# A change to a kernel

A Trainium2 kernel in Tile for eight cores. Each change is traced through the code before it is run; then its result is given, and at the end why.

## The inputs

From the reference program:

~~~python
kernel_name = 'mk_metaformer_d1_conv_nchw128_661d36'
_drawn_inputs = setup_float32
def setup_float32(seed: int = 0):
    np.random.seed(seed)
    _w = jnp.asarray
    def _rec_inputs():
        import jax
        import jax.numpy as jnp
        _gk = jax.random.key(0)
        x = 7.22e-05 + 1 * jax.random.normal(jax.random.fold_in(_gk, 1), (16, 128, 64, 64), jnp.float32)
        return x
    x = _rec_inputs()
    def _L0_conv_setup():
        import jax, jax.numpy as jnp
        import numpy as np
        from jax import lax
        DN = ('NCHW', 'OIHW', 'NCHW')
        key = jax.random.key(0)
        k1, k2, k3 = jax.random.split(key, 3)
        B, C, H, W = (16, 128, 64, 64)
        hid, ker = (128, 3)
        x = jax.random.normal(k1, (B, C, H, W), dtype=jnp.float32)
        W_is = jax.random.normal(k2, (4 * hid, C, 1, ker), dtype=jnp.float32) * 0.02
        b_is = jnp.zeros((4 * hid,), dtype=jnp.float32)
        W_ss = jax.random.normal(k3, (4 * hid, hid, 1, ker), dtype=jnp.float32) * 0.02
        b_ss = jnp.zeros((4 * hid,), dtype=jnp.float32)
        return {'x': x, 'W_is': W_is, 'b_is': b_is, 'W_ss': W_ss, 'b_ss': b_ss}
    _L0_conv_all = _L0_conv_setup()
    _L0_conv_in = {k: v for k, v in _L0_conv_all.items() if k in ('W_is', 'b_is', 'W_ss', 'b_ss', )}
    del _L0_conv_all
    def _L0_ffn_setup():
        import jax, jax.numpy as jnp
        import numpy as np
        BN_EPS = 1e-05
        key = jax.random.key(0)
        k1, k2, k3 = jax.random.split(key, 3)
        B, T, I, H = (64, 2048, 128, 128)
        x = jax.random.normal(k1, (B, T, I), dtype=jnp.float32)
        W = jax.random.normal(k2, (H, I), dtype=jnp.float32) * (1.0 / np.sqrt(I))
        V = jnp.linalg.qr(jax.random.normal(k3, (H, H), dtype=jnp.float32))[0]
        gamma = jnp.ones((H,), dtype=jnp.float32)
        beta = jnp.zeros((H,), dtype=jnp.float32)
        return {'x': x, 'W': W, 'V': V, 'gamma': gamma, 'beta': beta}
    _L0_ffn_all = _L0_ffn_setup()
    _L0_ffn_in = {k: v for k, v in _L0_ffn_all.items() if k in ('W', 'V', 'gamma', 'beta', )}
    del _L0_ffn_all
    return {
        "x": x,
        "L0_conv_W_is": _L0_conv_in["W_is"],
        "L0_conv_b_is": _L0_conv_in["b_is"],
        "L0_conv_W_ss": _L0_conv_in["W_ss"],
        "L0_conv_b_ss": _L0_conv_in["b_ss"],
        "L0_ffn_W": _L0_ffn_in["W"],
        "L0_ffn_V": _L0_ffn_in["V"],
        "L0_ffn_gamma": _L0_ffn_in["gamma"],
        "L0_ffn_beta": _L0_ffn_in["beta"],
    }
def setup_float32(seed=0):
    import zlib
    import numpy as np
    out = dict(_drawn_inputs(seed))
    spreads = {'L0_conv_b_is': (0.0, 0.1),
     'L0_conv_b_ss': (0.0, 0.1),
     'L0_ffn_gamma': (1.0, 0.551),
     'L0_ffn_beta': (0.0, 0.41)}
    factors = {'L0_conv_W_ss': 4.143}
    for name, (base, spread) in spreads.items():
        noise = np.random.default_rng([zlib.crc32(name.encode()), seed]).standard_normal(out[name].shape)
        drawn = base * np.exp(spread * noise) if base else spread * noise
        out[name] = jnp.asarray(drawn.astype(out[name].dtype))
    for name, factor in factors.items():
        out[name] = (out[name] * factor).astype(out[name].dtype)
    return out
def setup_inputs():
    return {k: jnp.asarray(v).astype(jnp.bfloat16) for k, v in setup_float32(0).items()}
~~~

## The kernel

This version passes the check below.

~~~python
import concourse.bass as bass
from concourse import mybir
from concourse.libnrt import PhysicalAddress, get_dma_mask_from_physical, logical_to_physical_core_id
from concourse.masks import make_identity
BF = mybir.dt.bfloat16
F32 = mybir.dt.float32
ALU = mybir.AluOpType
ACTF = mybir.ActivationFunctionType
ET = mybir.EngineType
NB = 2
HR, WC = 64, 64
NT = HR * WC
HP = 68
XP = 66
WARM = 6
L = 8
ST = 1024
SC = ST // L
STREAMS = [(b, t0) for b in range(NB) for t0 in range(0, NT, ST)]
PIECES = [(0, 0, 1024), (0, 1024, 1024), (0, 2048, 2048), (1, 0, 2048), (1, 2048, 2048)]
def input_shard_spec():
    return {"x": (("core_a", "core_b", "hbm"), None, None, None)}
def kernel(tc, ins, outs):
    nc = tc.nc
    x_d = ins["x"].rearrange("b c h w -> c b (h w)")
    out_d = outs[0].rearrange("b c h w -> b c (h w)")
    pid = nc.partition_id()
    with (
        tc.sbuf_pool(name="const", bufs=1) as cp,
        tc.sbuf_pool(name="big", bufs=1) as bp,
        tc.sbuf_pool(name="work", bufs=2) as wp,
        tc.psum_pool(name="ps", bufs=1) as pp,
        tc.tile_pool(name="dram", bufs=2, space=bass.MemoryType.DRAM) as dp,
    ):
        X = bp.tile([128, NB, NT], BF, name="X")
        XY = bp.tile([128, NB, HR, XP], BF, name="XY")
        H = bp.tile([128, NB, HR, HP], BF, name="H")
        TH = bp.tile([128, NB, NT + WARM], BF, name="TH")
        GA = bp.tile([128, 7, NB * NT], BF, name="GA")
        Yv = XY[:].rearrange("p b h w -> p (b h w)")
        def load_x(eng, b, lo, hi):
            eng.dma_start(out=X[:, b, lo:hi], in_=x_d[:, b, lo:hi])
        wis = GA[:, 0, 0:1536].rearrange("p (g c k) -> p g c k", g=4, k=3)
        wss = GA[:, 0, 1536:3072].rearrange("p (g c k) -> p g c k", g=4, k=3)
        wis_d = ins["L0_conv_W_is"].rearrange("(g o) c u k -> o g (c u) k", g=4)
        wss_d = ins["L0_conv_W_ss"].rearrange("(g o) c u k -> o g (c u) k", g=4)
        bias2 = cp.tile([128, 2, 4], BF, name="bias2")
        wv = cp.tile([128, 2, 128], BF, name="wv")
        gb = cp.tile([128, 2], BF, name="gb")
        load_x(nc.sync, 0, 0, 512)
        nc.scalar.dma_start(out=wis, in_=wis_d)
        load_x(nc.sync, 1, 0, 512)
        nc.scalar.dma_start(out=wss, in_=wss_d)
        nc.sync.dma_start(out=bias2[:, 0, :], in_=ins["L0_conv_b_is"].rearrange("(g o) -> o g", g=4))
        nc.sync.dma_start(out=bias2[:, 1, :], in_=ins["L0_conv_b_ss"].rearrange("(g o) -> o g", g=4))
        for b in range(NB):
            load_x(nc.sync, b, 512, 1536)
        for b in range(NB):
            load_x(nc.sync, b, 1536, 4096)
        nc.sync.dma_start(out=wv[:, 0, :], in_=ins["L0_ffn_W"][:, :])
        nc.sync.dma_start(out=wv[:, 1, :], in_=ins["L0_ffn_V"][:, :])
        nc.sync.dma_start(out=gb[:, 0:1], in_=ins["L0_ffn_gamma"].rearrange("(o u) -> o u", u=1))
        nc.sync.dma_start(out=gb[:, 1:2], in_=ins["L0_ffn_beta"].rearrange("(o u) -> o u", u=1))
        warm = cp.tile([128, 1], F32, name="warm")
        nc.vector.memset(warm[:], 0.0)
        nc.scalar.activation(warm[:], warm[:], ACTF.Sigmoid)
        ident = cp.tile([128, 128], BF, name="ident")
        make_identity(nc, ident[:])
        cen = cp.tile([128, 128], BF, name="cen")
        nc.vector.tensor_scalar(out=cen[:], in0=ident[:], scalar1=1.0 / 128, scalar2=None, op0=ALU.subtract)
        nident = cp.tile([128, 128], BF, name="nident")
        nc.vector.tensor_scalar(out=nident[:], in0=ident[:], scalar1=-1.0, scalar2=None, op0=ALU.mult)
        onec = cp.tile([128, 1], BF, name="onec")
        nc.vector.memset(onec[:], 1.0 / 128)
        mhalf = cp.tile([128, 8], F32, name="mhalf")
        nc.vector.memset(mhalf[:], -0.5)
        bm = cp.tile([128, 4, 128], BF, name="bm")
        nc.vector.memset(bm[:], 0.0)
        nc.vector.memset(XY[:, :, :, 0:2], 0.0)
        nc.vector.memset(XY[96:128, :, 0:8, 2:66], 1.0)
        nc.gpsimd.memset(H[:, :, :, 0:2], 0.0)
        nc.gpsimd.memset(H[:, :, :, 66:68], 0.0)
        ones = cp.tile([1, 512], BF, name="ones")
        nc.vector.memset(ones[:], 1.0)
        for b in range(NB):
            nc.sync.dma_start(out=XY[127:128, b, 8:64, 2:66],
                              in_=ones[:, 0:64].rearrange("p (a w) -> p a w", a=1).to_broadcast([1, 56, 64]))
        for b in range(NB):
            nc.sync.dma_start(out=TH[127:128, b, WARM:].rearrange("p (a w) -> p a w", w=512),
                              in_=ones[:].rearrange("p (a w) -> p a w", a=1).to_broadcast([1, 8, 512]))
        nc.vector.tensor_tensor(out=bm[:, :, 127], in0=bias2[:, 0, :], in1=bias2[:, 1, :], op=ALU.add)
        wT = cp.tile([128, 4, 5, 128], BF, name="wT")
        ptag = ["o0", "g0", "o1", "g1", "a0", "a1"]
        def bank(tag, shape, dt=F32):
            return pp.tile(shape, dt, name=tag)
        def prep_is(g):
            pt = bank(ptag[g % 2], [128, 2, 128])
            for k in range(2):
                nc.tensor.matmul(pt[:, k], wis[:, g, :, k], ident[:], start=(k == 0), stop=False)
                nc.tensor.matmul(pt[:, k], wis[:, g, 127:128, k].to_broadcast([128, 128]), nident[:],
                                 start=False, stop=False)
            nc.tensor.matmul(pt[:, 1], bm[:, g, :], ident[:], start=False, stop=True)
            nc.vector.tensor_copy(out=wT[:, g, 0:2], in_=pt[:])
        def prep_ss(g):
            pt = bank(ptag[2 + g % 2], [128, 8, 128], BF)
            for k in range(3):
                nc.tensor.transpose(pt[:, k, :], wss[:, g, :, k], ident[:])
            nc.scalar.copy(wT[:, g, 2:5], pt[:, 0:3, :])
        def ln_fast(src, dst, eps, n, parts, dtag, rtag):
            q = n // 128
            d = bank(dtag, [128, n])
            nc.tensor.matmul(d[:], cen[:], src, start=True, stop=True)
            sq = wp.tile([128, n], BF, name="sq")
            nc.scalar.activation(sq[:], d[:], ACTF.Square)
            rows = (lambda t: t[0:parts].rearrange("p (a w) -> p a w", w=64)) if len(dst.shape) == 3 else (lambda t: t[0:parts])
            nc.scalar.copy(dst, rows(d[:]))
            v = bank("E", [128, q])
            for j in range(q):
                nc.tensor.matmul(v[:, j:j + 1], sq[:, j * 128:(j + 1) * 128], onec[:], start=True, stop=True)
            ve = wp.tile([128, q], F32, name="vef")
            r = wp.tile([128, q], BF, name="rf")
            nc.vector.tensor_scalar(out=ve[:], in0=v[:], scalar1=eps, scalar2=None, op0=ALU.add)
            nc.gpsimd.tensor_tensor(out=r[:], in0=ve[:], in1=mhalf[:, 0:q], op=ALU.pow)
            rb = bank(rtag, [128, n])
            for j in range(q):
                nc.tensor.matmul(rb[:, j * 128:(j + 1) * 128], r[:, j:j + 1].to_broadcast([128, 128]), ident[:],
                                 start=True, stop=True)
            nc.vector.tensor_tensor(out=dst, in0=dst, in1=rows(rb[:]), op=ALU.mult)
        def xcols(b, r0, nr):
            return X[:, b, r0 * 64:(r0 + nr) * 64]
        def thcols(b, r0, nr):
            return TH[:, b, WARM + r0 * 64:WARM + (r0 + nr) * 64]
        bns = cp.tile([128, 32, 6], F32, name="bns")
        nbn = [0]
        def tok_add(b, r0, nr):
            blk = xcols(b, r0, nr).rearrange("p (a w) -> p a w", w=64)
            nc.gpsimd.tensor_tensor(out=blk, in0=blk, in1=H[:, b, r0:r0 + nr, 2:66], op=ALU.add)
        from collections import defaultdict
        jobs = defaultdict(list)
        def at(step, slot, fn):
            jobs[(step, slot)].append(fn)
        def run(step, slot):
            for fn in jobs.pop((step, slot), []):
                fn()
        def plan_unit(st, kind, s, q, b, r0):
            box = {}
            def f_cen():
                box["d"] = bank("D", [128, 256])
                nc.tensor.matmul(box["d"][:], cen[:], xcols(b, r0, 4), start=True, stop=True)
            def f_sq():
                box["sq"] = wp.tile([128, 256], BF, name="sq")
                nc.scalar.activation(box["sq"][:], box["d"][:], ACTF.Square)
            def f_cp():
                if kind == "x":
                    nc.scalar.copy(XY[0:127, b, r0:r0 + 4, 2:66], box["d"][0:127].rearrange("p (a w) -> p a w", w=64))
                else:
                    nc.scalar.copy(thcols(b, r0, 4)[0:127], box["d"][0:127])
            def f_v():
                box["v"] = bank("E", [128, 2])
                for j in range(2):
                    nc.tensor.matmul(box["v"][:, j:j + 1], box["sq"][:, j * 128:(j + 1) * 128], onec[:],
                                     start=True, stop=True)
            def f_eps():
                if q == 0:
                    st["ve"] = wp.tile([128, 8], F32, name="ve")
                nc.vector.tensor_scalar(out=st["ve"][:, 2 * q:2 * q + 2], in0=box["v"][:],
                                        scalar1=1e-6 if kind == "x" else 1e-5, scalar2=None, op0=ALU.add)
            at(s, "pe1", f_cen)
            at(s, "act1", f_sq)
            at(s, "act2", f_cp)
            at(s + 1, "pe1", f_v)
            at(s + 1, "dve1", f_eps)
        def plan_batch(kind, s, units):
            st = {}
            for q, (b, r0) in enumerate(units):
                plan_unit(st, kind, s + q, q, b, r0)
            n = 2 * len(units)
            def f_pow():
                st["r"] = wp.tile([128, 8], BF, name="r")
                nc.gpsimd.tensor_tensor(out=st["r"][:, 0:n], in0=st["ve"][:, 0:n], in1=mhalf[:, 0:n], op=ALU.pow)
            def f_rt():
                st["rt"] = bank("E", [8, 128])
                nc.tensor.matmul(st["rt"][0:n, :], st["r"][:, 0:n], ident[:], start=True, stop=True)
            def f_rc():
                st["rs"] = wp.tile([8, 128], BF, name="rs")
                nc.scalar.copy(st["rs"][0:n, :], st["rt"][0:n, :])
                st["rd"] = dp.tile([8, 128], BF, name="rd")
                nc.sync.dma_start(out=st["rd"][0:n, :], in_=st["rs"][0:n, :])
                st["rb"] = wp.tile([128, 1024], BF, name="rb")
                nc.sync.dma_start(out=st["rb"][:, 0:n * 128],
                                  in_=st["rd"][0:n, :].rearrange("q t -> (q t)").partition_broadcast(128))
            def f_mul(q, b, r0):
                if kind == "x":
                    blk = XY[0:127, b, r0:r0 + 4, 2:66]
                    rr = st["rb"][0:127, q * 256:(q + 1) * 256].rearrange("p (a w) -> p a w", w=64)
                else:
                    blk = thcols(b, r0, 4)[0:127]
                    rr = st["rb"][0:127, q * 256:(q + 1) * 256]
                nc.gpsimd.tensor_tensor(out=blk, in0=blk, in1=rr, op=ALU.mult)
            e = s + len(units)
            at(e, "pool", f_pow)
            late = 1 if kind == "t" else 0
            at(e + 2 + late, "pe2", f_rt)
            at(e + 2 + late, "act2", f_rc)
            for q, (b, r0) in enumerate(units):
                at(e + 4 + late + q // 2, "pool", lambda q=q, b=b, r0=r0: f_mul(q, b, r0))
            return e + 7
        def plan_wx(s, b, r0, n=4):
            box = {}
            def f_wx():
                box["w"] = bank("E", [128, n * 64])
                nc.tensor.matmul(box["w"][:], wvT[:, 0, :], thcols(b, r0, n), start=True, stop=True)
            def f_bn():
                nc.vector.bn_stats(out=bns[:, nbn[0], :], in_=box["w"][:])
                nbn[0] += 1
            at(s, "pe2", f_wx)
            at(s, "dve2", f_bn)
        cst = [None] * NB
        gates = [None] * NB
        def lstm_is(b, s):
            A = bank(f"a{b}", [128, 2, 64])
            G = bank(f"g{b}", [128, 64])
            O = bank(f"o{b}", [128, 64])
            gates[b] = (A, G, O)
            for g, ap, first, last in ((0, A[:, 0], 1, 0), (1, A[:, 1], 0, 1), (3, G[:], 1, 1), (2, O[:], 1, 1)):
                nc.tensor.matmul(ap, wT[:, g, 1, :], XY[:, b, s, 2:66], start=bool(first), stop=False)
                nc.tensor.matmul(ap, wT[:, g, 0, :], XY[:, b, s, 1:65], start=False, stop=bool(s == 0 and last))
        def lstm_ss(b, s):
            if s == 0:
                return
            A, G, O = gates[b]
            for g, ap, last in ((0, A[:, 0], 0), (1, A[:, 1], 1), (3, G[:], 1), (2, O[:], 1)):
                for k in range(3):
                    nc.tensor.matmul(ap, wT[:, g, 2 + k, :], H[:, b, s - 1, 1 + k:65 + k],
                                     start=False, stop=bool(k == 2 and last))
        live = [dict() for _ in range(NB)]
        def act_ifg(b):
            A, G, O = gates[b]
            m = live[b]
            m["sif"] = wp.tile([128, 2, 64], BF, name=f"sif{b}")
            m["gg"] = wp.tile([128, 64], BF, name=f"gg{b}")
            nc.scalar.activation(m["sif"][:], A[:], ACTF.Sigmoid)
            nc.scalar.activation(m["gg"][:], G[:], ACTF.Tanh)
        def act_o(b):
            m = live[b]
            m["oo"] = wp.tile([128, 64], BF, name=f"oo{b}")
            nc.scalar.activation(m["oo"][:], gates[b][2][:], ACTF.Sigmoid)
        def dve_fi(b, s):
            m = live[b]
            m["ig"] = wp.tile([128, 64], BF, name=f"ig{b}")
            if s:
                m["fc"] = wp.tile([128, 64], F32, name=f"fc{b}")
                nc.vector.tensor_tensor(out=m["fc"][:], in0=m["sif"][:, 1], in1=cst[b][:], op=ALU.mult)
            nc.vector.tensor_tensor(out=m["ig"][:], in0=m["sif"][:, 0], in1=m["gg"][:], op=ALU.mult)
        def dve_add(b, s):
            m = live[b]
            c = wp.tile([128, 64], F32, name=f"c{b}")
            if s:
                nc.vector.tensor_tensor(out=c[:], in0=m["fc"][:], in1=m["ig"][:], op=ALU.add)
            else:
                nc.vector.tensor_copy(out=c[:], in_=m["ig"][:])
            cst[b] = c
        def act_c(b):
            live[b]["th"] = wp.tile([128, 64], BF, name=f"th{b}")
            nc.scalar.activation(live[b]["th"][:], cst[b][:], ACTF.Tanh)
        def dve_h(b, s):
            nc.vector.tensor_tensor(out=H[:, b, s, 2:66], in0=live[b]["oo"][:], in1=live[b]["th"][:], op=ALU.mult)
        for b in range(NB):
            ln_fast(xcols(b, 0, 4), XY[0:127, b, 0:4, 2:66], 1e-6, 256, 127, ("a0", "a1")[b], ("D", "D")[b])
        for g in range(4):
            prep_is(g)
        for g in range(4):
            prep_ss(g)
        for b in range(NB):
            ln_fast(xcols(b, 4, 4), XY[0:127, b, 4:8, 2:66], 1e-6, 256, 127, ("a0", "a1")[b], ("D", "D")[b])
        wvT = cp.tile([128, 2, 128], BF, name="wvT")
        wbox = {}
        wn = cp.tile([128, 1], BF, name="wn")
        bmw = cp.tile([128, 128], BF, name="bmw")
        y0 = cp.tile([128, NB, NT // L], BF, name="y0")
        TAGS = ["a0", "g0", "o0", "a1", "g1", "o1", "D", "E"]
        def prep_w():
            wbox["p"] = bank("E", [128, 2, 128])
            nc.tensor.matmul(wbox["p"][:, 0], wv[:, 0, :], ident[:], start=True, stop=False)
            nc.tensor.matmul(wbox["p"][:, 0], wv[:, 0, 127:128].to_broadcast([128, 128]), nident[:],
                             start=False, stop=False)
            nc.tensor.matmul(wbox["p"][:, 1], wv[:, 1, :], ident[:], start=False, stop=True)
        def prep_wc():
            nc.vector.tensor_scalar(out=wn[:], in0=wv[:, 0, 127:128], scalar1=-1.0, scalar2=None, op0=ALU.mult)
            nc.gpsimd.memset(bmw[:], 0.0)
            nc.gpsimd.memset(y0[:], 0.5)
            for b in range(NB):
                nc.gpsimd.memset(TH[:, b, 0:WARM], 0.0)
            nc.vector.tensor_copy(out=wvT[:], in_=wbox["p"][:])
        def batch_units(k):
            return [(0, 8 * k), (1, 8 * k), (0, 8 * k + 4), (1, 8 * k + 4)]
        plan_batch("x", 0, [(0, 8), (1, 8), (0, 12), (1, 12)])
        for k in range(2, 8):
            plan_batch("x", 8 * (k - 1) - 4, batch_units(k))
        at(8, "pe2", prep_w)
        at(8, "dve2", prep_wc)
        for k in range(7):
            for j, (b, r0) in enumerate(batch_units(k)):
                at(8 * k + 4 + 4 * (j // 2), "pool", lambda b=b, r0=r0: tok_add(b, r0, 4))
            e = plan_batch("t", 8 * (k + 1), batch_units(k))
            for j, (b, r0) in enumerate(batch_units(k)):
                plan_wx(e + j, b, r0)
        ORDER = {ET.PE, ET.Activation, ET.DVE}
        with tc.manual_schedule(engines=ORDER):
            lstm_is(0, 0)
            lstm_is(1, 0)
            for s in range(HR):
                lstm_ss(0, s)
                act_ifg(0)
                act_o(0)
                run(s, "pe1")
                run(s, "act1")
                dve_fi(0, s)
                dve_add(0, s)
                run(s, "dve1")
                lstm_ss(1, s)
                act_ifg(1)
                act_c(0)
                act_o(1)
                dve_fi(1, s)
                dve_h(0, s)
                if s + 1 < HR:
                    lstm_is(0, s + 1) if False else None
                dve_add(1, s)
                old = list(gates)
                if s + 1 < HR:
                    lstm_is(0, s + 1)
                run(s, "pe2")
                run(s, "act2")
                run(s, "dve2")
                gates_b1 = old[1]
                if s + 1 < HR:
                    lstm_is(1, s + 1)
                act_c(1)
                dve_h(1, s)
                run(s, "pool")
        slots = ["pe1", "act1", "dve1", "pe2", "act2", "dve2", "pool"]
        left = sorted(jobs, key=lambda k: (k[0], slots.index(k[1])))
        for key in left:
            run(*key)
        for b in range(NB):
            tok_add(b, 56, 8)
            ln_fast(xcols(b, 56, 8), thcols(b, 56, 8)[0:127], 1e-5, 512, 127, ("a0", "a1")[b], ("g0", "g1")[b])
            wx = bank(("o0", "o1")[b], [128, 512])
            nc.tensor.matmul(wx[:], wvT[:, 0, :], thcols(b, 56, 8), start=True, stop=True)
            for hf in range(2):
                nc.vector.bn_stats(out=bns[:, nbn[0], :], in_=wx[:, hf * 256:(hf + 1) * 256])
                nbn[0] += 1
        mv = cp.tile([128, 3], F32, name="mv")
        nc.vector.memset(mv[:, 0:1], 1.0)
        nc.vector.bn_aggr(out=mv[:, 1:3], in_=bns[:].rearrange("p a b -> p (a b)"))
        allmv = cp.tile([128, 8, 3], F32, name="allmv")
        with tc.collective(replica_groups=[list(range(8))], shared_outs=[allmv[:], GA[:]], sems=1 + len(PIECES)) as cc:
            inc = cc.remote_dma_broadcast_einops(allmv[:], mv[:], remote_sem=cc.sems[0], repeat="R p c -> S p R c")
            cc.wait_inc(cc.sems[0], inc, acquire=[allmv[:]])
            tot = cp.tile([128, 2], F32, name="tot")
            nc.vector.bn_aggr(out=tot[:], in_=allmv[:].rearrange("p r c -> p (r c)"))
            rstd = cp.tile([128, 1], F32, name="rstd")
            ve = cp.tile([128, 1], F32, name="vetot")
            nc.vector.tensor_scalar(out=ve[:], in0=tot[:, 1:2], scalar1=1e-5, scalar2=None, op0=ALU.add)
            nc.gpsimd.tensor_tensor(out=rstd[:], in0=ve[:], in1=mhalf[:, 0:1], op=ALU.pow)
            sc = cp.tile([128, 1], F32, name="sc")
            nc.vector.tensor_tensor(out=sc[:], in0=rstd[:], in1=gb[:, 0:1], op=ALU.mult)
            dg = cp.tile([128, 2, 128], BF, name="dg")
            nc.vector.tensor_scalar(out=dg[:, 0], in0=ident[:], scalar1=sc[:], scalar2=None, op0=ALU.mult)
            nc.vector.scalar_tensor_tensor(out=dg[:, 1], in0=ident[:], scalar=sc[:], in1=dg[:, 0],
                                           op0=ALU.mult, op1=ALU.subtract)
            nc.vector.scalar_tensor_tensor(out=bmw[:, 127:128], in0=tot[:, 0:1], scalar=sc[:], in1=gb[:, 1:2],
                                           op0=ALU.mult, op1=ALU.subtract)
            wps = bank("E", [128, 128])
            for j in range(2):
                nc.tensor.matmul(wps[:], wv[:, 0, :], dg[:, j], start=(j == 0), stop=False)
                nc.tensor.matmul(wps[:], wn[:].to_broadcast([128, 128]), dg[:, j], start=False, stop=False)
            nc.tensor.matmul(wps[:], bmw[:], nident[:], start=False, stop=True)
            wsT = cp.tile([128, 128], BF, name="wsT")
            nc.vector.tensor_copy(out=wsT[:], in_=wps[:])
            YP = NT + L
            HF = H[:, 0].rearrange("p h w -> p (h w)")
            def ycol(b, first):
                base = b * YP + L - 1 + first
                return Yv[:, base:base + (SC - 1) * L + 1:L]
            def ywarm(i, w):
                return HF[:, (2 * i + w % 2) * SC:(2 * i + w % 2 + 1) * SC]
            for i, (b, t0) in enumerate(STREAMS):
                if t0 == 0:
                    nc.gpsimd.memset(HF[:, 2 * i * SC:(2 * i + 1) * SC:SC], 0.0)
                    nc.gpsimd.memset(HF[:, (2 * i + 1) * SC:(2 * i + 1) * SC + 1], 0.0)
            def rnn_step(i, w):
                b, t0 = STREAMS[i]
                p = bank(TAGS[2 * (i % 4) + w % 2], [128, SC])
                tb = t0 + w
                nc.tensor.matmul(p[:], wsT[:], TH[:, b, tb:tb + (SC - 1) * L + 1:L], start=True, stop=False)
                if w == 0:
                    rhs = y0[:, b, t0 // L:t0 // L + SC]
                elif w <= WARM:
                    rhs = ywarm(i, w - 1)
                else:
                    rhs = ycol(b, t0 + w - WARM)
                nc.tensor.matmul(p[:], wvT[:, 1, :], rhs, start=False, stop=True)
                if w < WARM:
                    s0 = 1 if t0 == 0 else 0
                    nc.scalar.activation(ywarm(i, w)[:, s0:], p[:, s0:], ACTF.Sigmoid)
                else:
                    nc.scalar.activation(ycol(b, t0 + w - WARM + 1), p[:], ACTF.Sigmoid)
            def finish(b, t0, n):
                for u in range(t0, t0 + n, ST):
                    nc.vector.tensor_tensor(out=X[:, b, u:u + ST], in0=X[:, b, u:u + ST],
                                            in1=Yv[:, b * YP + L + u:b * YP + L + u + ST], op=ALU.add)
            def send(q):
                b, t0, n = PIECES[q]
                col = b * NT + t0
                for arm in tc.SwitchCoreId([ET.Pool, ET.SP]):
                    rank = arm.logical % 8
                    first = logical_to_physical_core_id(arm.logical - rank, arm.node_id_4, trn_type="TRN2")
                    if rank:
                        dst = PhysicalAddress.from_phys(first, node_id=arm.node_id_4)
                        mask = get_dma_mask_from_physical(int(arm) % 128, first)
                        cc.remote_dma(GA[:, rank - 1, col:col + n], X[:, b, t0:t0 + n], remote_sem=cc.sems[1 + q],
                                      pid=dst.pnc, routing_id=dst.rid, dma_engine_mask=mask)
                    else:
                        total = sum(bin(get_dma_mask_from_physical(
                            logical_to_physical_core_id(arm.logical + r, arm.node_id_4, trn_type="TRN2"), first)).count("1")
                            for r in range(1, 8))
                        nc.sync.dma_start(out=out_d[b, :, t0:t0 + n], in_=X[:, b, t0:t0 + n])
                        cc.wait_inc(cc.sems[1 + q], total, acquire=[GA[:, :, col:col + n]])
                        for r in range(1, 8):
                            nc.sync.dma_start(out=out_d[2 * r + b, :, t0:t0 + n], in_=GA[:, r - 1, col:col + n])
            done = 0
            for i in range(0, len(STREAMS), 2):
                for w in range(WARM + L):
                    rnn_step(i, w)
                    rnn_step(i + 1, w)
                ready = sum(n for _, _, n in PIECES[:done])
                while done < len(PIECES) and ready + PIECES[done][2] <= (i + 2) * ST:
                    finish(*PIECES[done])
                    send(done)
                    ready += PIECES[done][2]
                    done += 1
~~~

## The check

Each version is built for the chip and then run in the instruction-level simulator with its race detector on. The run must end, and the outputs must be finite and agree with the reference within bounds. A version can fail by a data race, a semaphore race, a deadlock, NaN or inf, wrong values, a read of memory that it has not written, or a refusal by the build. The simulator fills memory that was never written with NaN and refuses most reads of bytes that still belong to an earlier tile. Tile gives a tile its slot at its first write; tiles of one tag take their slots in the order in which the code first writes them, while other ready work may be reordered; a deadlock over slots is found when the kernel is built.

## Change 1, to the kernel above

~~~diff
--- before.py
+++ after.py
@@ -24,7 +24,6 @@
     nc = tc.nc
     x_d = ins["x"].rearrange("b c h w -> c b (h w)")
     out_d = outs[0].rearrange("b c h w -> b c (h w)")
-    pid = nc.partition_id()
     with (
         tc.sbuf_pool(name="const", bufs=1) as cp,
         tc.sbuf_pool(name="big", bufs=1) as bp,
@@ -38,8 +37,6 @@
         TH = bp.tile([128, NB, NT + WARM], BF, name="TH")
         GA = bp.tile([128, 7, NB * NT], BF, name="GA")
         Yv = XY[:].rearrange("p b h w -> p (b h w)")
-        def load_x(eng, b, lo, hi):
-            eng.dma_start(out=X[:, b, lo:hi], in_=x_d[:, b, lo:hi])
         wis = GA[:, 0, 0:1536].rearrange("p (g c k) -> p g c k", g=4, k=3)
         wss = GA[:, 0, 1536:3072].rearrange("p (g c k) -> p g c k", g=4, k=3)
         wis_d = ins["L0_conv_W_is"].rearrange("(g o) c u k -> o g (c u) k", g=4)
@@ -47,16 +44,14 @@
         bias2 = cp.tile([128, 2, 4], BF, name="bias2")
         wv = cp.tile([128, 2, 128], BF, name="wv")
         gb = cp.tile([128, 2], BF, name="gb")
-        load_x(nc.sync, 0, 0, 512)
         nc.scalar.dma_start(out=wis, in_=wis_d)
-        load_x(nc.sync, 1, 0, 512)
+        nc.sync.dma_start(out=X[:, :, 0:256], in_=x_d[:, :, 0:256])
         nc.scalar.dma_start(out=wss, in_=wss_d)
         nc.sync.dma_start(out=bias2[:, 0, :], in_=ins["L0_conv_b_is"].rearrange("(g o) -> o g", g=4))
         nc.sync.dma_start(out=bias2[:, 1, :], in_=ins["L0_conv_b_ss"].rearrange("(g o) -> o g", g=4))
-        for b in range(NB):
-            load_x(nc.sync, b, 512, 1536)
-        for b in range(NB):
-            load_x(nc.sync, b, 1536, 4096)
+        nc.sync.dma_start(out=X[:, :, 256:512], in_=x_d[:, :, 256:512])
+        nc.sync.dma_start(out=X[:, :, 512:1536], in_=x_d[:, :, 512:1536])
+        nc.sync.dma_start(out=X[:, :, 1536:4096], in_=x_d[:, :, 1536:4096])
         nc.sync.dma_start(out=wv[:, 0, :], in_=ins["L0_ffn_W"][:, :])
         nc.sync.dma_start(out=wv[:, 1, :], in_=ins["L0_ffn_V"][:, :])
         nc.sync.dma_start(out=gb[:, 0:1], in_=ins["L0_ffn_gamma"].rearrange("(o u) -> o u", u=1))
@@ -66,66 +61,78 @@
         nc.scalar.activation(warm[:], warm[:], ACTF.Sigmoid)
         ident = cp.tile([128, 128], BF, name="ident")
         make_identity(nc, ident[:])
-        cen = cp.tile([128, 128], BF, name="cen")
-        nc.vector.tensor_scalar(out=cen[:], in0=ident[:], scalar1=1.0 / 128, scalar2=None, op0=ALU.subtract)
-        nident = cp.tile([128, 128], BF, name="nident")
-        nc.vector.tensor_scalar(out=nident[:], in0=ident[:], scalar1=-1.0, scalar2=None, op0=ALU.mult)
         onec = cp.tile([128, 1], BF, name="onec")
         nc.vector.memset(onec[:], 1.0 / 128)
         mhalf = cp.tile([128, 8], F32, name="mhalf")
         nc.vector.memset(mhalf[:], -0.5)
         bm = cp.tile([128, 4, 128], BF, name="bm")
         nc.vector.memset(bm[:], 0.0)
+        ones = cp.tile([1, 512], BF, name="ones")
+        nc.vector.memset(ones[:], 1.0)
         nc.vector.memset(XY[:, :, :, 0:2], 0.0)
         nc.vector.memset(XY[96:128, :, 0:8, 2:66], 1.0)
+        cen = cp.tile([128, 128], BF, name="cen")
+        nc.vector.tensor_scalar(out=cen[:], in0=ident[:], scalar1=1.0 / 128, scalar2=None, op0=ALU.subtract)
+        nident = cp.tile([128, 128], BF, name="nident")
+        nc.vector.tensor_scalar(out=nident[:], in0=ident[:], scalar1=-1.0, scalar2=None, op0=ALU.mult)
         nc.gpsimd.memset(H[:, :, :, 0:2], 0.0)
         nc.gpsimd.memset(H[:, :, :, 66:68], 0.0)
-        ones = cp.tile([1, 512], BF, name="ones")
-        nc.vector.memset(ones[:], 1.0)
         for b in range(NB):
             nc.sync.dma_start(out=XY[127:128, b, 8:64, 2:66],
                               in_=ones[:, 0:64].rearrange("p (a w) -> p a w", a=1).to_broadcast([1, 56, 64]))
         for b in range(NB):
             nc.sync.dma_start(out=TH[127:128, b, WARM:].rearrange("p (a w) -> p a w", w=512),
                               in_=ones[:].rearrange("p (a w) -> p a w", a=1).to_broadcast([1, 8, 512]))
-        nc.vector.tensor_tensor(out=bm[:, :, 127], in0=bias2[:, 0, :], in1=bias2[:, 1, :], op=ALU.add)
         wT = cp.tile([128, 4, 5, 128], BF, name="wT")
-        ptag = ["o0", "g0", "o1", "g1", "a0", "a1"]
+        ptag = ["a0", "g0", "a1", "g1"]
         def bank(tag, shape, dt=F32):
             return pp.tile(shape, dt, name=tag)
         def prep_is(g):
-            pt = bank(ptag[g % 2], [128, 2, 128])
+            pt = bank(ptag[g], [128, 2, 128])
             for k in range(2):
                 nc.tensor.matmul(pt[:, k], wis[:, g, :, k], ident[:], start=(k == 0), stop=False)
                 nc.tensor.matmul(pt[:, k], wis[:, g, 127:128, k].to_broadcast([128, 128]), nident[:],
                                  start=False, stop=False)
             nc.tensor.matmul(pt[:, 1], bm[:, g, :], ident[:], start=False, stop=True)
             nc.vector.tensor_copy(out=wT[:, g, 0:2], in_=pt[:])
-        def prep_ss(g):
-            pt = bank(ptag[2 + g % 2], [128, 8, 128], BF)
-            for k in range(3):
-                nc.tensor.transpose(pt[:, k, :], wss[:, g, :, k], ident[:])
-            nc.scalar.copy(wT[:, g, 2:5], pt[:, 0:3, :])
-        def ln_fast(src, dst, eps, n, parts, dtag, rtag):
-            q = n // 128
-            d = bank(dtag, [128, n])
-            nc.tensor.matmul(d[:], cen[:], src, start=True, stop=True)
-            sq = wp.tile([128, n], BF, name="sq")
-            nc.scalar.activation(sq[:], d[:], ACTF.Square)
-            rows = (lambda t: t[0:parts].rearrange("p (a w) -> p a w", w=64)) if len(dst.shape) == 3 else (lambda t: t[0:parts])
-            nc.scalar.copy(dst, rows(d[:]))
-            v = bank("E", [128, q])
-            for j in range(q):
-                nc.tensor.matmul(v[:, j:j + 1], sq[:, j * 128:(j + 1) * 128], onec[:], start=True, stop=True)
-            ve = wp.tile([128, q], F32, name="vef")
-            r = wp.tile([128, q], BF, name="rf")
-            nc.vector.tensor_scalar(out=ve[:], in0=v[:], scalar1=eps, scalar2=None, op0=ALU.add)
-            nc.gpsimd.tensor_tensor(out=r[:], in0=ve[:], in1=mhalf[:, 0:q], op=ALU.pow)
-            rb = bank(rtag, [128, n])
-            for j in range(q):
-                nc.tensor.matmul(rb[:, j * 128:(j + 1) * 128], r[:, j:j + 1].to_broadcast([128, 128]), ident[:],
-                                 start=True, stop=True)
-            nc.vector.tensor_tensor(out=dst, in0=dst, in1=rows(rb[:]), op=ALU.mult)
+        def prep_ss(q):
+            pt = bank(("D", "E")[q], [128, 2, 3, 128], BF)
+            for j in range(2):
+                for k in range(3):
+                    nc.tensor.transpose(pt[:, j, k, :], wss[:, 2 * q + j, :, k], ident[:])
+            if q:
+                at(0, "dve1", lambda: nc.vector.tensor_copy(out=wT[:, 2:4, 2:5], in_=pt[:]))
+            else:
+                jobs[(0, "act1")].insert(0, lambda: nc.scalar.copy(wT[:, 0:2, 2:5], pt[:]))
+        class Fast:
+            def __init__(self, src, dst, eps, dtag, vtag, rtag):
+                self.src, self.dst, self.eps, self.tags = src, dst, eps, (dtag, vtag, rtag)
+            def rows(self, t):
+                return t[0:127].rearrange("p (a w) -> p a w", w=self.dst.shape[-1]) if len(self.dst.shape) == 3 else t[0:127]
+            def centre(self):
+                self.d = bank(self.tags[0], [128, 256])
+                nc.tensor.matmul(self.d[:], cen[:], self.src, start=True, stop=True)
+            def square(self):
+                self.sq = wp.tile([128, 256], BF, name="sq")
+                nc.scalar.activation(self.sq[:], self.d[:], ACTF.Square)
+            def copy(self):
+                nc.scalar.copy(self.dst, self.rows(self.d[:]))
+            def var(self):
+                self.v = bank(self.tags[1], [128, 2])
+                for j in range(2):
+                    nc.tensor.matmul(self.v[:, j:j + 1], self.sq[:, j * 128:(j + 1) * 128], onec[:], start=True, stop=True)
+            def rstd(self):
+                ve = wp.tile([128, 2], F32, name="vef")
+                self.r = wp.tile([128, 2], BF, name="rf")
+                nc.vector.tensor_scalar(out=ve[:], in0=self.v[:], scalar1=self.eps, scalar2=None, op0=ALU.add)
+                nc.gpsimd.tensor_tensor(out=self.r[:], in0=ve[:], in1=mhalf[:, 0:2], op=ALU.pow)
+            def spread(self):
+                self.rb = bank(self.tags[2], [128, 256])
+                for j in range(2):
+                    nc.tensor.matmul(self.rb[:, j * 128:(j + 1) * 128], self.r[:, j:j + 1].to_broadcast([128, 128]),
+                                     ident[:], start=True, stop=True)
+            def scale(self):
+                nc.vector.tensor_tensor(out=self.dst, in0=self.dst, in1=self.rows(self.rb[:]), op=ALU.mult)
         def xcols(b, r0, nr):
             return X[:, b, r0 * 64:(r0 + nr) * 64]
         def thcols(b, r0, nr):
@@ -170,6 +177,32 @@
             at(s, "act2", f_cp)
             at(s + 1, "pe1", f_v)
             at(s + 1, "dve1", f_eps)
+        def plan_single(kind, s, b, r0, rb_step, wx_step=None):
+            st = {}
+            plan_unit(st, kind, s, 0, b, r0)
+            def f_pow():
+                st["r"] = wp.tile([128, 2], BF, name="r2")
+                nc.gpsimd.tensor_tensor(out=st["r"][:], in0=st["ve"][:, 0:2], in1=mhalf[:, 0:2], op=ALU.pow)
+            def f_rb(tag="E"):
+                st["rp"] = bank(tag, [128, 256])
+                for j in range(2):
+                    nc.tensor.matmul(st["rp"][:, j * 128:(j + 1) * 128], st["r"][:, j:j + 1].to_broadcast([128, 128]),
+                                     ident[:], start=True, stop=True)
+            def f_mul():
+                if kind == "x":
+                    blk = XY[0:127, b, r0:r0 + 4, 2:66]
+                    rr = st["rp"][0:127, :].rearrange("p (a w) -> p a w", w=64)
+                else:
+                    blk = thcols(b, r0, 4)[0:127]
+                    rr = st["rp"][0:127, :]
+                nc.vector.tensor_tensor(out=blk, in0=blk, in1=rr, op=ALU.mult)
+            at(s + 1, "pool", f_pow)
+            if rb_step is not None:
+                at(rb_step, "pe2", f_rb)
+                at(rb_step, "dve2", f_mul)
+            if wx_step is not None:
+                plan_wx(wx_step, b, r0)
+            return f_rb, f_mul
         def plan_batch(kind, s, units):
             st = {}
             for q, (b, r0) in enumerate(units):
@@ -205,14 +238,17 @@
             for q, (b, r0) in enumerate(units):
                 at(e + 4 + late + q // 2, "pool", lambda q=q, b=b, r0=r0: f_mul(q, b, r0))
             return e + 7
-        def plan_wx(s, b, r0, n=4):
+        def make_wx(b, r0):
             box = {}
-            def f_wx():
-                box["w"] = bank("E", [128, n * 64])
-                nc.tensor.matmul(box["w"][:], wvT[:, 0, :], thcols(b, r0, n), start=True, stop=True)
+            def f_wx(tag="E"):
+                box["w"] = bank(tag, [128, 256])
+                nc.tensor.matmul(box["w"][:], wvT[:, 0, :], thcols(b, r0, 4), start=True, stop=True)
             def f_bn():
                 nc.vector.bn_stats(out=bns[:, nbn[0], :], in_=box["w"][:])
                 nbn[0] += 1
+            return f_wx, f_bn
+        def plan_wx(s, b, r0):
+            f_wx, f_bn = make_wx(b, r0)
             at(s, "pe2", f_wx)
             at(s, "dve2", f_bn)
         cst = [None] * NB
@@ -265,14 +301,6 @@
             nc.scalar.activation(live[b]["th"][:], cst[b][:], ACTF.Tanh)
         def dve_h(b, s):
             nc.vector.tensor_tensor(out=H[:, b, s, 2:66], in0=live[b]["oo"][:], in1=live[b]["th"][:], op=ALU.mult)
-        for b in range(NB):
-            ln_fast(xcols(b, 0, 4), XY[0:127, b, 0:4, 2:66], 1e-6, 256, 127, ("a0", "a1")[b], ("D", "D")[b])
-        for g in range(4):
-            prep_is(g)
-        for g in range(4):
-            prep_ss(g)
-        for b in range(NB):
-            ln_fast(xcols(b, 4, 4), XY[0:127, b, 4:8, 2:66], 1e-6, 256, 127, ("a0", "a1")[b], ("D", "D")[b])
         wvT = cp.tile([128, 2, 128], BF, name="wvT")
         wbox = {}
         wn = cp.tile([128, 1], BF, name="wn")
@@ -292,23 +320,70 @@
             for b in range(NB):
                 nc.gpsimd.memset(TH[:, b, 0:WARM], 0.0)
             nc.vector.tensor_copy(out=wvT[:], in_=wbox["p"][:])
+        def start():
+            two = lambda t, r0: t[:, :, r0 * 64:(r0 + 2) * 64]
+            F = [Fast(two(X, 2 * i), None, 1e-6, ("o0", "o1")[i], ("D", "E")[i], ("o0", "o1")[i]) for i in range(2)]
+            for i, f in enumerate(F):
+                f.dst = XY[0:127, :, 2 * i:2 * i + 2, 2:66]
+                f.rows = lambda t: t[0:127].rearrange("p (b a w) -> p b a w", b=2, w=64)
+            F += [Fast(xcols(b, 4, 4), XY[0:127, b, 4:8, 2:66], 1e-6, ("D", "E")[b], ("D", "E")[b], "E") for b in range(NB)]
+            for f in F[:2]:
+                f.centre()
+                f.square()
+                f.copy()
+                f.var()
+                f.rstd()
+            nc.vector.tensor_tensor(out=bm[:, :, 127], in0=bias2[:, 0, :], in1=bias2[:, 1, :], op=ALU.add)
+            for g in range(3):
+                prep_is(g)
+            F[0].spread()
+            F[0].scale()
+            prep_is(3)
+            F[1].spread()
+            F[1].scale()
+            for f in F[2:]:
+                f.centre()
+                f.square()
+                f.copy()
+                f.var()
+                f.rstd()
+            lstm_is(0, 0)
+            lstm_is(1, 0)
+            for q in range(2):
+                prep_ss(q)
+            for b, f in enumerate(F[2:]):
+                at(b, "pe2", f.spread)
+                at(b, "dve2", f.scale)
         def batch_units(k):
             return [(0, 8 * k), (1, 8 * k), (0, 8 * k + 4), (1, 8 * k + 4)]
-        plan_batch("x", 0, [(0, 8), (1, 8), (0, 12), (1, 12)])
+        for j, (b, r0) in enumerate([(0, 8), (1, 8), (0, 12), (1, 12)]):
+            plan_single("x", j, b, r0, j + 2)
         for k in range(2, 8):
             plan_batch("x", 8 * (k - 1) - 4, batch_units(k))
         at(8, "pe2", prep_w)
         at(8, "dve2", prep_wc)
-        for k in range(7):
+        for k in range(6):
             for j, (b, r0) in enumerate(batch_units(k)):
                 at(8 * k + 4 + 4 * (j // 2), "pool", lambda b=b, r0=r0: tok_add(b, r0, 4))
             e = plan_batch("t", 8 * (k + 1), batch_units(k))
             for j, (b, r0) in enumerate(batch_units(k)):
-                plan_wx(e + j, b, r0)
+                if k < 5 or j < 2:
+                    plan_wx(e + j + (2 if k == 5 else 0), b, r0)
+        for r0, st, steps in ((48, 53, (56, 57, 58, None)), (52, 57, (59, 60, None, None))):
+            for b in range(NB):
+                at(r0 + 3, "pool", lambda b=b, r0=r0: tok_add(b, r0, 4))
+                plan_single("t", st + b, b, r0, steps[b], steps[2 + b])
+        last = []
+        for b in range(NB):
+            at(59, "pool", lambda b=b: tok_add(b, 56, 4))
+            last.append(plan_single("t", 61 + b, b, 56, None))
+        def tok_add_last(b):
+            blk = xcols(b, 60, 4).rearrange("p (a w) -> p a w", w=64)
+            nc.vector.tensor_tensor(out=blk, in0=blk, in1=H[:, b, 60:64, 2:66], op=ALU.add)
+        at(63, "dve2", lambda: tok_add_last(0))
         ORDER = {ET.PE, ET.Activation, ET.DVE}
         with tc.manual_schedule(engines=ORDER):
-            lstm_is(0, 0)
-            lstm_is(1, 0)
+            start()
             for s in range(HR):
                 lstm_ss(0, s)
                 act_ifg(0)
@@ -339,18 +414,50 @@
                 act_c(1)
                 dve_h(1, s)
                 run(s, "pool")
-        slots = ["pe1", "act1", "dve1", "pe2", "act2", "dve2", "pool"]
-        left = sorted(jobs, key=lambda k: (k[0], slots.index(k[1])))
-        for key in left:
-            run(*key)
-        for b in range(NB):
-            tok_add(b, 56, 8)
-            ln_fast(xcols(b, 56, 8), thcols(b, 56, 8)[0:127], 1e-5, 512, 127, ("a0", "a1")[b], ("g0", "g1")[b])
-            wx = bank(("o0", "o1")[b], [128, 512])
-            nc.tensor.matmul(wx[:], wvT[:, 0, :], thcols(b, 56, 8), start=True, stop=True)
-            for hf in range(2):
-                nc.vector.bn_stats(out=bns[:, nbn[0], :], in_=wx[:, hf * 256:(hf + 1) * 256])
-                nbn[0] += 1
+            tok_add_last(1)
+            F = [Fast(xcols(b, 60, 4), thcols(b, 60, 4)[0:127], 1e-5, f"a{b}", f"g{b}", f"g{b}") for b in range(NB)]
+            W = {u: make_wx(*u) for u in [(0, 44), (1, 44), (1, 48), (0, 52), (1, 52), (0, 56), (1, 56), (0, 60), (1, 60)]}
+            def wx(b, r0, tag):
+                W[b, r0][0](tag)
+            def bn(b, r0):
+                W[b, r0][1]()
+            F[0].centre()
+            F[0].square()
+            last[0][0]("D")
+            last[1][0]("E")
+            F[1].centre()
+            F[1].square()
+            F[0].copy()
+            F[1].copy()
+            last[0][1]()
+            last[1][1]()
+            F[0].var()
+            F[0].rstd()
+            wx(0, 44, "o0")
+            wx(1, 44, "o1")
+            bn(0, 44)
+            F[1].var()
+            F[1].rstd()
+            bn(1, 44)
+            wx(1, 48, "D")
+            bn(1, 48)
+            F[0].spread()
+            F[0].scale()
+            wx(0, 52, "E")
+            wx(1, 52, "o0")
+            bn(0, 52)
+            bn(1, 52)
+            F[1].spread()
+            F[1].scale()
+            wx(0, 60, "o1")
+            wx(0, 56, "D")
+            wx(1, 56, "E")
+            bn(0, 60)
+            bn(0, 56)
+            bn(1, 56)
+            wx(1, 60, "a0")
+            bn(1, 60)
+        assert not jobs, sorted(jobs)
         mv = cp.tile([128, 3], F32, name="mv")
         nc.vector.memset(mv[:, 0:1], 1.0)
         nc.vector.bn_aggr(out=mv[:, 1:3], in_=bns[:].rearrange("p a b -> p (a b)"))
~~~

### Trace

1. The hunks, in the diff's order.
- `pid` and `load_x` go.
- X arrives by four sync DMAs, each `[128, 2, n]`, at columns 0:256, 256:512, 512:1536 and 1536:4096.
- The `ones`, `cen` and `nident` lines move, and the `bm` column add moves into `start()`.
- `ptag` becomes a0, g0, a1, g1. `prep_ss(q)` covers two gates in bank D or E, with its copy deferred into step 0. `ln_fast` becomes class `Fast`.
- New `plan_single` (tags ve, r2, E, or a tag passed in), and `make_wx` split out of `plan_wx`.
- `start()` replaces the preamble inside `manual_schedule`.
- Rows 8 to 15 become four x singles. t batches stop at k=5, rows 48 to 59 become t singles, and rows 60 to 63 run in a hand-ordered tail.
- `assert not jobs` replaces the leftover sweep.

2. X loads. The ranges 0:256, 256:512, 512:1536 and 1536:4096 tile 4096 for both b. `two(X, 0)` is columns 0:128 and `two(X, 2)` is 128:256, both inside the first DMA; `xcols(b, 4, 4)` is 256:512, the second. `pid` has no remaining printed use. Closed.

3. `Fast` in paired form. `self.src` is `[128, 2, 128]` and the output `d` is `[128, 256]`. The element counts agree at 256, one moving stream within 512 columns, and the Trainium skill describes operands as a start plus step/count pairs, so a two-level free pattern is encodable. Whether the builder wants equal ranks is not printed; this stays a small risk. `dst` is `XY[0:127, :, 2i:2i+2, 2:66]`, shape `[127, 2, 2, 64]`, and the overridden `rows` gives `p b a w` with b=2, a=2, w=64: the same shape and token order as `src`. Three free levels on ACT and DVE match the 3-D layout the skill names for `tensor_tensor`. Partition 127 stays 1.0 from the XY memset over rows 0 to 7.

4. Banks in `start()`. F0: d in o0, v in D, rb in o0. F1: o1, E, o1. F0's rb needs d released by `square` and `copy`, both earlier on ACT. F2 puts d then v in D, F3 in E: each v waits for the ACT copy of its d, and each d for the earlier `rstd` on DVE. `prep_is(0..3)` uses a0, g0, a1, g1 once each, all evacuated by DVE before `lstm_is(0,0)` and `lstm_is(1,0)` take them. o0 and o1 are freed by `F[0].scale()` and `F[1].scale()`.
DVE order is eps0, eps1, bm, wT0 to 2, scale0, wT3, scale1, eps2, eps3. PE order is c0, v0, c1, v1, is0 to 2, spread0, is3, spread1, c2, v2, c3, v3. Each wait points to something earlier in the other list, so no cycle appears. `rf` and `vef` have two slots: F2's `rf` needs F0's spread, already passed; F2 and F3 then keep theirs until steps 0 and 1.

5. `prep_ss`. `[128, 2, 3, 128]` BF is 1536 bytes, below one 2048-byte bank, and transposes overwrite, so the cleared written-bits lose nothing. Its D copy is `jobs[(0, "act1")].insert(0, ...)`, while step 0's `pe1` runs `f_cen`, a new D tile, before that copy appears in the code. Does this deadlock? `f_cen` on PE waits for the old tile's release, which waits for the ACT copy. ACT order is act_ifg(0), act_o(0), that copy, then `f_sq`. The copy needs only earlier transposes; insertion at index 0 puts it before `f_sq`, which needs `f_cen`. Had it been appended, PE and ACT would wait on each other. A slot is taken at first write and a release depends on all accessors, so the new write waits correctly.
E's copy is in step 0 `dve1`, before `F[2].spread` takes E at `pe2`. wT columns 2:5 are complete before `lstm_ss(0,1)`.

6. x singles. Units at s=0..3: D at `pe1`, v at s+1, pow at s+1, spread and scale at s+2, so steps 2 to 5. F2's and F3's spreads use E at steps 0 and 1. No step has two E tiles in `pe2`, and `f_v`'s reader at `dve1` precedes `pe2`. Row 4 is read by `lstm_is(0,4)` at step 3, after the scales at steps 0 and 1; row 8 at step 7, after steps 2 and 3; row 12 at step 11, after steps 4 and 5. The third r2 tile, at step 3 `pool`, needs the first's reader at step 2: satisfied.

7. Late schedule. Batch k=5 has units at 48 to 51, rt at 55, muls at 57 and 58, and wx at 61 and 62. Batch k=4 has wx at 51 to 54; the last x batch has rt at 50. Singles: row 48 units at 53 and 54, spreads 56 and 57, wx 58; row 52 units at 57 and 58, spreads 59 and 60; row 56 units at 61 and 62. One E tile per `pe2` at 50 to 62, and one D unit per step.
Token adds: rows 48 to 51 at step 51 pool, 52 to 55 at 55, 56 to 59 at 59. Each follows the last `dve_h(1, s)` it needs and precedes its unit. The latest job is step 63 (v, eps, pow of the last single, and `tok_add_last(0)`, which follows `dve_h(0,63)`). `run` pops keys, so the assertion holds.

8. `bns` has 32 entries. Batches k=0..4 give 20, k=5 gives 2, (0,48) gives 1, and the W dictionary has 9, all called: 20+2+1+9 = 32. Each covers 256 tokens, 8192 in all, so `bn_aggr` reads no unwritten entry.

9. Tail. D and E hold the last spreads until both scales. o0 carries wx(0,44), then wx(1,52) after bn(0,44); o1 carries wx(1,44), then wx(0,60) after bn(1,44). D carries wx(1,48), then wx(0,56) after bn(1,48); E carries wx(0,52), then wx(1,56) after bn(0,52). a0 is reused for wx(1,60) after F0's square and copy. g0 and g1 hold v then rb, v being read by `rstd` in between. wx(0,60) follows F0's scale, wx(1,60) F1's scale, and the row 56 products follow `last[b][1]()`. TH partition 127 comes from the ones DMA. r2 keeps two live tiles in two slots.

10. Remaining. SBUF shrinks where `sq` falls to 256 columns; r2 is tiny. `wis` and `wss` in GA are still read well before the statistics exchange that precedes any send. The pow on Pool reads SBUF only.

11. Weighing. No count, slot cycle or early read fails. The riskiest new access is `f_cen`'s D write ahead of the deferred weight copy, closed by the `insert(0, ...)`. The rank difference of the paired matmul leaves a small chance of a build refusal. The forecast is a pass.

Verdict before the run: it passes the check (chance of passing: 82 in 100).

### Result

The version passed the check.

## Why change 1 passed

A near version deadlocked:

~~~text
concourse.bass_interp.DeadlockException: Deadlock detected!
Tile D_291 (needed by I-292, InstMatmult from kernel.py::156) is waiting for a slot of tag 'D' (without tag= or offset=, a tile's tag is its name) of pool 'ps' (bufs=1); all of that tag's slots are held by D_271.
If the tiles on a line above must be live at the same time, raise bufs= for their tag or give some of them another tag.
Core 0, ins I-294, InstActivation from kernel.py::159 deadlocked waiting for instruction I-292, InstMatmult from kernel.py::156 to complete in instruction I-294
[cut]
~~~

From that version to this one:

~~~diff
--- before.py
+++ after.py
@@ -104,5 +104,5 @@
                 at(0, "dve1", lambda: nc.vector.tensor_copy(out=wT[:, 2:4, 2:5], in_=pt[:]))
             else:
-                at(0, "act1", lambda: nc.scalar.copy(wT[:, 0:2, 2:5], pt[:]))
+                jobs[(0, "act1")].insert(0, lambda: nc.scalar.copy(wT[:, 0:2, 2:5], pt[:]))
         class Fast:
             def __init__(self, src, dst, eps, dtag, vtag, rtag):
~~~

The easiest place to break is bank `D` at step 0. `prep_ss(0)` fills a `D` tile with transposes and leaves its evacuation to a job. In step 0 `run(s, "pe1")` then issues `f_cen`, which takes a new `D` tile from a pool with `bufs=1`, and `run(s, "act1")` issues `f_sq`, which reads that new tile. ACT follows code order inside `manual_schedule`, so the old tile's copy must stand ahead of `f_sq`. The line `jobs[(0, "act1")].insert(0, lambda: nc.scalar.copy(wT[:, 0:2, 2:5], pt[:]))` puts it there, because `plan_single("x", 0, ...)` registered `f_sq` before `start()` ran.

The near version used `at(0, "act1", ...)`, which appends. ACT then met `f_sq` first. The message agrees: matmul I-292 waits for a slot of tag 'D' held by D_271, and activation I-294 waits for I-292. D_271 is the tile that `prep_ss(0)` filled, the last `D` tile before step 0's `f_cen`, and its copy is queued behind I-294, which closes the cycle. The printed part does not name that copy, but its place in the queue is the only line that differs between the two versions. The rule, one slot per tag plus in-order ACT issue, comes from the code and the message.

The `E` half may be appended: `dve1` comes before the step's first new `E` tile, at `pe2`.

On a chip. No chip run of this version is shown, and a pass in the simulator leaves that open.

The trace in hindsight. Step 5 decided it, and named in advance the failure that an append would give. Step 4's bank order, step 8's 32 `bns` entries (20+2+1+9) and step 9's tail reuse recount correctly.

Step 7 recounts correctly too. `plan_batch` returns its own `e + 7` with `e = s + len(units)`, so batch k=5 returns 48 + 4 + 7 = 59 and its wx run at 61 and 62, while batch k=4 returns 51 and its wx run at 51 to 54. Each `pe2` from 50 to 62 then takes one `E` tile.

The pass settles step 3's rank doubt for this build.

To carry over. When a tile's evacuation is deferred into a job queue under a manual schedule, check that it is issued on its engine before any instruction that depends on the next tile of the same single-slot tag; appending and inserting at the front differ.
